# A change to a kernel

A Trainium2 kernel in Tile for eight cores. Each change is traced through the code before it is run; then its result is given, and at the end why.

## The reference

~~~python
import numpy as np
import jax
import jax.numpy as jnp
def _softmax(x, axis=-1):
    return jax.nn.softmax(x, axis=axis)
def _gelu(x):
    return jax.nn.gelu(x, approximate=True)
def _silu(x):
    return jax.nn.silu(x)
def _sigmoid(x):
    return jax.nn.sigmoid(x)
def _layernorm(x, axis=-1, eps=1e-5):
    m = jnp.mean(x, axis=axis, keepdims=True)
    v = jnp.var(x, axis=axis, keepdims=True)
    return (x - m) / jnp.sqrt(v + eps)
def _scatter_add(tgt, idx, src, axis=0):
    return tgt.at[idx].add(src)
def _segment_sum(src, seg, n):
    return jax.ops.segment_sum(src, seg, n)
kernel_name = 'mk_rec_standalone_d1_rec_eca47e'
def setup_float32(seed: int = 0):
    np.random.seed(seed)
    _w = jnp.asarray
    def _rec_inputs():
        import jax
        import jax.numpy as jnp
        _rk = jax.random.key(0)
        r_x = -0.000520686 + 1.00062 * jax.random.normal(jax.random.fold_in(_rk, 1), (4096, 32, 16), jnp.float32)
        return r_x
    r_x = _rec_inputs()
    def _L0_rec_setup():
        import jax, jax.numpy as jnp
        import numpy as np
        EPS = 1e-05
        ROWS, FIELDS, EMB = (4096, 32, 16)
        def _batchnorm(h, gamma, beta):
            mean = jnp.mean(h, axis=(0, 2), keepdims=True)
            var = jnp.var(h, axis=(0, 2), keepdims=True)
            return (h - mean) * jax.lax.rsqrt(var + EPS) * gamma[None, :, None] + beta[None, :, None]
        def _cin_layer(out, x, W, b, gamma, beta):
            r, _, e = x.shape
            h = jnp.einsum('rne,rfe->rnfe', out, x).reshape(r, -1, e)
            h = jnp.einsum('rce,oc->roe', h, W) + b[None, :, None]
            return _batchnorm(h, gamma, beta)
        key = jax.random.key(0)
        k = jax.random.split(key, 5)
        x = jax.random.normal(k[0], (ROWS, FIELDS, EMB), dtype=jnp.float32)
        W1 = jax.random.normal(k[1], (128, 1024), dtype=jnp.float32) * (1.0 / np.sqrt(1024))
        b1 = jax.random.normal(k[2], (128,), dtype=jnp.float32) * 0.01
        W2 = jax.random.normal(k[3], (128, 2048), dtype=jnp.float32) * (1.0 / np.sqrt(2048))
        b2 = jax.random.normal(k[4], (128,), dtype=jnp.float32) * 0.01
        g1 = jnp.ones((128,), jnp.float32)
        beta1 = jnp.zeros((128,), jnp.float32)
        g2 = jnp.ones((128,), jnp.float32)
        beta2 = jnp.zeros((128,), jnp.float32)
        return {'x': x, 'W1': W1, 'b1': b1, 'g1': g1, 'beta1': beta1, 'W2': W2, 'b2': b2, 'g2': g2, 'beta2': beta2}
    _L0_rec_all = _L0_rec_setup()
    _L0_rec_in = {k: v for k, v in _L0_rec_all.items() if k in ('W1', 'b1', 'g1', 'beta1', 'W2', 'b2', 'g2', 'beta2', )}
    del _L0_rec_all
    return {
        "r_x": r_x,
        "L0_rec_W1": _L0_rec_in["W1"],
        "L0_rec_b1": _L0_rec_in["b1"],
        "L0_rec_g1": _L0_rec_in["g1"],
        "L0_rec_beta1": _L0_rec_in["beta1"],
        "L0_rec_W2": _L0_rec_in["W2"],
        "L0_rec_b2": _L0_rec_in["b2"],
        "L0_rec_g2": _L0_rec_in["g2"],
        "L0_rec_beta2": _L0_rec_in["beta2"],
    }
def reference_float32(r_x, L0_rec_W1, L0_rec_b1, L0_rec_g1, L0_rec_beta1, L0_rec_W2, L0_rec_b2, L0_rec_g2, L0_rec_beta2):
    import jax
    import jax.numpy as jnp
    def _L0_rec_ref(x, W1, b1, g1, beta1, W2, b2, g2, beta2):
        import jax, jax.numpy as jnp
        import numpy as np
        EPS = 1e-05
        ROWS, FIELDS, EMB = (4096, 32, 16)
        def _batchnorm(h, gamma, beta):
            mean = jnp.mean(h, axis=(0, 2), keepdims=True)
            var = jnp.var(h, axis=(0, 2), keepdims=True)
            return (h - mean) * jax.lax.rsqrt(var + EPS) * gamma[None, :, None] + beta[None, :, None]
        def _cin_layer(out, x, W, b, gamma, beta):
            r, _, e = x.shape
            h = jnp.einsum('rne,rfe->rnfe', out, x).reshape(r, -1, e)
            h = jnp.einsum('rce,oc->roe', h, W) + b[None, :, None]
            return _batchnorm(h, gamma, beta)
        h1 = _cin_layer(x, x, W1, b1, g1, beta1)
        out, direct1 = (h1[:, :64], h1[:, 64:])
        direct2 = _cin_layer(out, x, W2, b2, g2, beta2)
        agg = jnp.concatenate([direct1, direct2], axis=1)
        return agg.sum(axis=-1)
    y = _L0_rec_ref(r_x, L0_rec_W1, L0_rec_b1, L0_rec_g1, L0_rec_beta1, L0_rec_W2, L0_rec_b2, L0_rec_g2, L0_rec_beta2)
    return y
def setup_inputs():
    return {k: jnp.asarray(v).astype(jnp.bfloat16) for k, v in setup_float32(0).items()}
def reference(**inputs):
    out = reference_float32(**{k: v.astype(jnp.float32) for k, v in inputs.items()})
    return jax.tree.map(lambda v: v.astype(jnp.bfloat16), out)
~~~

## The kernel

This version passes the check below.

~~~python
from concourse import mybir
import concourse.bass as bass
MARKS = (0, 1, 2, 3, 8, 12, 16)
GROUPS = [(0, 1, 3), (0, 4, 3), (1, 4, 3), (2, 4, 3), (4, 5, 1), (3, 4, 3)]
POOL_GROUP = 5
ALL = [list(range(8))]
EPS = 1e-5
NTOK = 65536.0
def input_shard_spec():
    return {"r_x": (("core_a", "core_b", "hbm"), None, None)}
def kernel(tc, ins, outs):
    nc = tc.nc
    bf, f32 = mybir.dt.bfloat16, mybir.dt.float32
    A = mybir.ActivationFunctionType
    O = mybir.AluOpType
    X = mybir.AxisListType.X
    E = mybir.EngineType
    x, out = ins["r_x"], outs[0]
    diffs = set([0])
    for i, j, n in GROUPS:
        for k in range(n):
            d = (MARKS[j + k] - MARKS[i]) % 32
            diffs.add(min(d, 32 - d))
    assert diffs == set(range(17))
    with (
        tc.sbuf_pool(name="cst", bufs=1) as cp,
        tc.sbuf_pool(name="wrk", bufs=1) as wp,
        tc.tile_pool(name="dr", bufs=1, space=bass.MemoryType.DRAM) as dp,
        tc.psum_pool(name="ps", bufs=1) as pp,
        tc.manual_schedule(engines={E.PE, E.DVE, E.Activation, E.Pool, E.SP}),
    ):
        early = tc.sbuf_pool(name="early", bufs=1)
        ep = early.__enter__()
        cnt = [0]
        def psum(shape, dtype, bank):
            cnt[0] += 1
            return pp.tile(shape, dtype, name=f"ps{cnt[0]}", offset=2048 * bank)
        def p1_tile():
            return ep.tile([128, 3, 512], bf, name="p1", tag="p1", bufs=7)
        def psq_tile():
            return ep.tile([128, 1, 512], bf, name="psq", tag="psq", bufs=2)
        spare = {"p1": [p1_tile()], "psq": [psq_tile()]}
        wz = ep.tile([128, 512], bf, name="wz")
        nc.vector.memset(wz[:], 0.0)
        def keep_warm(n, bank):
            pz = psum([128, 512], f32, bank)
            for _ in range(n):
                nc.tensor.matmul(pz[:], lhsT=wz[:, 0:128], rhs=wz[:], start=True, stop=True)
        xs = ep.tile([128, 4, 32, 16], bf, name="xs")
        xv = x.rearrange("(p a) f e -> p a (f e)", a=4)
        w1 = ep.tile([128, 1024], bf, name="w1")
        w2 = ep.tile([128, 2048], bf, name="w2")
        nc.sync.dma_start(out=xs[:, 0].rearrange("p f e -> p (f e)"), in_=xv[:, 0])
        nc.scalar.dma_start(out=xs[:, 1].rearrange("p f e -> p (f e)"), in_=xv[:, 1])
        nc.scalar.dma_start(out=w1[:], in_=ins["L0_rec_W1"][:, :])
        nc.scalar.dma_start(out=w2[:], in_=ins["L0_rec_W2"][:, :])
        nc.sync.dma_start(out=xs[:, 2:4].rearrange("p a f e -> p a (f e)"), in_=xv[:, 2:4])
        warm = cp.tile([128, 1], f32, name="warm")
        nc.vector.memset(warm[:], 1.0)
        nc.scalar.activation(out=warm[:], in_=warm[:], func=A.Sqrt)
        ident = cp.tile([128, 128], bf, name="ident")
        nc.gpsimd.memset(ident[:], 1.0)
        nc.gpsimd.affine_select(out=ident[:], in_=ident[:], compare_op=O.is_equal, fill=0.0, base=0,
                                pattern=[[-1, 128]], channel_multiplier=1)
        perm = ep.tile([128, 6, 4, 32], bf, name="perm")
        idq = ident[:].rearrange("p (q f) -> p q f", q=4)
        for n_, m in enumerate(MARKS[1:]):
            nc.vector.tensor_copy(out=perm[:, n_, :, 0 : 32 - m], in_=idq[:, :, m:32])
            nc.vector.tensor_copy(out=perm[:, n_, :, 32 - m : 32], in_=idq[:, :, 0:m])
        gb_raw = cp.tile([128, 4], bf, name="gb_raw")
        e16 = cp.tile([64, 128], f32, name="e16")
        nc.gpsimd.memset(e16[:], 0.0)
        for i in range(4):
            nc.gpsimd.affine_select(out=e16[:], in_=e16[:], compare_op=O.not_equal, fill=1.0, base=-16 * i,
                                    pattern=[[-1, 16], [0, 8]], channel_multiplier=1)
        mask4 = cp.tile([64, 4], f32, name="mask4")
        nc.gpsimd.memset(mask4[:], 1.0)
        nc.gpsimd.affine_select(out=mask4[:], in_=mask4[:], compare_op=O.is_ge, fill=0.0, base=0,
                                pattern=[[-16, 4]], channel_multiplier=1)
        nc.gpsimd.affine_select(out=mask4[:], in_=mask4[:], compare_op=O.is_ge, fill=0.0, base=15,
                                pattern=[[16, 4]], channel_multiplier=-1)
        m1 = cp.tile([8, 128], bf, name="m1")
        nc.gpsimd.memset(m1[:], 1.0)
        nc.gpsimd.affine_select(out=m1[:], in_=m1[:], compare_op=O.is_equal, fill=0.0, base=0,
                                pattern=[[0, 16], [1, 8]], channel_multiplier=-1)
        m2 = cp.tile([8, 4, 8, 4], bf, name="m2")
        nc.gpsimd.memset(m2[:], 0.0)
        for j in range(4):
            nc.gpsimd.memset(m2[:, j, :, j], -1.0 / NTOK)
        nc.gpsimd.affine_select(out=m2[:], in_=m2[:], compare_op=O.is_equal, fill=0.0, base=0,
                                pattern=[[0, 4], [1, 8], [0, 4]], channel_multiplier=-1)
        we = ep.tile([128, 48, 48], bf, name="we")
        w1v = w1[:].rearrange("o (u v) -> o u v", u=32)
        def wdiag(u0, v0):
            return bass.AP(we.tensor, 48 * u0 + v0, [list(we.ap[0]), [49, 32]])
        wslot, pairs = {}, [None] * 17
        n0 = 1
        for g, (i, j, n) in enumerate(GROUPS):
            for k in range(n):
                half = (MARKS[j + k] - MARKS[i]) % 32 == 16
                wslot[g, k] = 16 if half else n0
                pairs[wslot[g, k]] = (MARKS[i], MARKS[j + k])
                n0 += not half
        pairs[0] = (0, 0)
        wsum = ep.tile([128, 16, 32], bf, name="wsum")
        def weight_sums(g, eng):
            i, j, n = GROUPS[g]
            n -= (g, n - 1) in wslot and wslot[g, n - 1] == 16
            u, v, dv = MARKS[i], MARKS[j], MARKS[j + 1] - MARKS[j] if n > 1 else 1
            a, b = wdiag(u, v), wdiag(v, u)
            a = bass.AP(a.tensor, a.offset, [a.ap[0], [dv, n], [49, 32]])
            b = bass.AP(b.tensor, b.offset, [b.ap[0], [48 * dv, n], [49, 32]])
            eng.tensor_tensor(out=wsum[:, wslot[g, 0] : wslot[g, 0] + n], in0=a, in1=b, op=O.add)
        rt = [ep.tile([128, 6, 512], bf, name=f"rt{a}") for a in range(4)]
        xt = cp.tile([128, 4, 512], bf, name="xt")
        w1t = ep.tile([128, 17, 128], bf, name="w1t")
        def xpose(dst, a):
            for k in range(4):
                for q in range(4):
                    nc.tensor.transpose(dst[32 * q : 32 * q + 32, 128 * k : 128 * k + 128], xs[:, a, :, 4 * k + q], ident[:])
        def rotmm(a, n, bank):
            t = psum([128, 512], f32, bank)
            nc.tensor.matmul(t[:], lhsT=perm[:, n].rearrange("p q f -> p (q f)"), rhs=xt[:, a], start=True, stop=True)
            return rt[a][:, n], t[:]
        xd1 = [None] + [dp.tile([4, 64, 512], bf, name=f"xd1_{a}") for a in range(1, 4)]
        xd2 = [dp.tile([32, 4, 512], bf, name=f"xd2_{a}") for a in range(4)]
        def spread(a):
            for h in range(2):
                nc.sync.dma_start(out=xd1[a][:, 32 * h : 32 * h + 32], in_=xt[:, a])
        def rotate(a):
            nc.sync.dma_start(out=rt[a][:, 0:3], in_=bass.AP(xd1[a].tensor, 512, [[64 * 512, 4], [512, 32], [1, 1536]]))
            for m in (4, 5, 6):
                nc.sync.dma_start(out=rt[a][:, m - 1], in_=xd1[a][:, MARKS[m] : MARKS[m] + 32])
        def write2(a):
            if a < 3:
                nc.sync.dma_start(out=xd2[a][:].rearrange("f q t -> q f t"), in_=xt[:, a])
                return
            for g in range(2):
                nc.sync.dma_start(out=xd2[a][:].rearrange("f q t -> f (q t)").rearrange("f (g q t) -> g q f t", g=2, q=4)[g],
                                  in_=xt[:, a, 256 * g : 256 * g + 256])
        psq0 = ep.tile([128, 1, 512], bf, name="psq0")
        keep_warm(5, 5)
        px = [psum([128, 1024], bf, b) for b in (7, 6)]
        xpose(px[0][:, 0:512], 0)
        nc.vector.tensor_copy(out=xt[:, 0], in_=px[0][:, 0:512])
        nc.vector.tensor_copy(out=we[:, 0:32, 0:32], in_=w1v)
        xpose(px[1][:, 0:512], 1)
        nc.vector.tensor_copy(out=xt[:, 1], in_=px[1][:, 0:512])
        rots = [rotmm(0, n, n) for n in range(4)]
        for n in range(3):
            nc.scalar.copy(out=rots[n][0], in_=rots[n][1])
        nc.vector.tensor_copy(out=we[:, 0:32, 32:48], in_=we[:, 0:32, 0:16])
        nc.vector.tensor_copy(out=we[:, 32:48], in_=we[:, 0:16])
        for g in range(6):
            weight_sums(g, nc.vector if g < 2 else nc.gpsimd)
        xpose(px[1][:, 512:1024], 2)
        nc.vector.tensor_copy(out=xt[:, 2], in_=px[1][:, 512:1024])
        spread(1)
        spread(2)
        rotate(1)
        rotate(2)
        rots.append(rotmm(0, 4, 0))
        rots.append(rotmm(0, 5, 1))
        nc.scalar.copy(out=rots[3][0], in_=rots[3][1])
        nc.vector.tensor_copy(out=rots[5][0], in_=rots[5][1])
        nc.scalar.copy(out=rots[4][0], in_=rots[4][1])
        def rest_of_x():
            xpose(px[0][:, 512:1024], 3)
            nc.scalar.copy(out=xt[:, 3], in_=px[0][:, 512:1024])
            spread(3)
            write2(0)
            for k, nm in enumerate(("g1", "beta1", "g2", "beta2")):
                nc.sync.dma_start(out=gb_raw[:, k : k + 1], in_=ins["L0_rec_" + nm][:].unsqueeze(1))
            rotate(3)
        def xsrc(a, j):
            s = xd2[a][:].rearrange("(f j) q t -> j f q t", j=4)[j]
            return s.rearrange("f q t -> f (q t)").unsqueeze(0).to_broadcast([16, 8, 2048])
        def weights(b):
            pw = psum([128, 4, 128], bf, (4, 5, 4, 5)[b])
            for d in range(4 * b, 4 * b + 4):
                for q in range(4):
                    nc.tensor.transpose(pw[32 * q : 32 * q + 32, d % 4], wsum[:, d] if d else wdiag(0, 0), ident[:])
            nc.scalar.copy(out=w1t[:, 4 * b : 4 * b + 4], in_=pw[:])
        def weights16():
            pw = psum([128, 128], bf, 6)
            for q in range(4):
                nc.tensor.transpose(pw[32 * q : 32 * q + 32], wdiag(*pairs[16]), ident[:])
            nc.scalar.copy(out=w1t[:, 16], in_=pw[:])
        weights(0)
        nc.scalar.activation(out=psq0[:, 0], in_=xt[:, 0], func=A.Square)
        psel = psum([128, 512], f32, 6)
        for j in range(4):
            nc.tensor.matmul(psel[:, 128 * j : 128 * j + 128], lhsT=m1[:], start=True, stop=True,
                             rhs=m2[:, j].rearrange("b f j -> b (f j)").unsqueeze(1).to_broadcast([8, 4, 32]))
        sel = cp.tile([128, 4, 128], bf, name="sel")
        nc.scalar.copy(out=sel[:].rearrange("p j f -> p (j f)"), in_=psel[:])
        stp = [[cp.tile([128, (13, 16)[l]], f32, name=f"stp{l}{k}") for k in range(2)] for l in range(2)]
        st0 = cp.tile([128, 3, 2], f32, name="st0")
        st1 = cp.tile([128, 2, 2], f32, name="st1")
        nc.gpsimd.memset(st0[:], 0.0)
        sdt = [cp.tile([128, 6], f32, name=f"sdt{k}") for k in range(2)]
        for l in range(2):
            nc.gpsimd.memset(stp[l][0][:], 0.0)
            nc.gpsimd.memset(stp[l][1][:], 0.0)
            nc.gpsimd.memset(stp[l][1][:, (12, 15)[l] : (13, 16)[l]], EPS / 8.0)
            nc.gpsimd.memset(sdt[l][:], 0.0)
        nc.gpsimd.memset(sdt[1][64:128, 4:5], EPS / 8.0)
        dup = cp.tile([128, 64], bf, name="dup")
        gb = cp.tile([128, 4], f32, name="gb")
        bn = cp.tile([128, 2], f32, name="bn")
        b16 = cp.tile([128, 2], f32, name="b16")
        bm = cp.tile([64, 4], f32, name="bm")
        def pool_consts():
            nc.gpsimd.tensor_tensor(out=dup[:], in0=ident[:, 0:64], in1=ident[:, 64:128], op=O.add)
            nc.gpsimd.tensor_copy(out=gb[:], in_=gb_raw[:])
            for l in range(2):
                nc.gpsimd.tensor_scalar(out=bn[:, l : l + 1], in0=gb[:, 2 * l + 1 : 2 * l + 2], scalar1=NTOK, scalar2=None, op0=O.mult)
            for l in range(2):
                nc.gpsimd.tensor_scalar(out=b16[:, l : l + 1], in0=gb[:, 2 * l + 1 : 2 * l + 2], scalar1=16.0, scalar2=None, op0=O.mult)
            nc.gpsimd.tensor_scalar(out=bm[:], in0=mask4[:], scalar1=bn[0:64, 0:1], scalar2=None, op0=O.mult)
        zs = {}
        def newz(l, a):
            zs[l, a] = wp.tile([128, 2048], bf, name="z", tag="z", bufs=6)
            return zs[l, a]
        def esum(z, dst, lo, n=2048):
            t = wp.tile([128, 1024], bf, name="tree", tag="tree", bufs=1)
            nc.vector.tensor_tensor(out=t[lo:, 0 : n // 2], in0=z[lo:, 0 : n // 2], in1=z[lo:, n // 2 : n], op=O.add)
            while n > 512:
                n //= 2
                nc.vector.tensor_tensor(out=t[lo:, 0 : n // 2], in0=t[lo:, 0 : n // 2], in1=t[lo:, n // 2 : n], op=O.add)
            nc.vector.tensor_tensor(out=dst, in0=t[lo:, 0:128], in1=t[lo:, 128:256], op=O.add)
        def src(a, m, n):
            return rt[a][:, m - 1 : m - 1 + n] if m else xt[:, a : a + 1]
        def sq(a):
            p = spare["psq"].pop() if spare["psq"] else psq_tile()
            nc.scalar.activation(out=p[:, 0], in_=src(a, 0, 1)[:, 0], func=A.Square)
            return p
        def prod(a, g):
            i, j, n = GROUPS[g]
            eng = nc.gpsimd if g == POOL_GROUP or g == 4 and a in (1, 2) else nc.vector
            p = spare["p1"].pop() if spare["p1"] else p1_tile()
            in0 = src(a, i, 1)
            eng.tensor_tensor(out=p[:, 0:n], in0=in0.to_broadcast([128, n, 512]) if n > 1 else in0,
                              in1=src(a, j, n), op=O.mult)
            return p
        def l1mm(acc, p, d, k, first, last, half=None):
            for q in range(4):
                s = slice(32 * q, 32 * q + 32)
                if half is None:
                    nc.tensor.matmul(acc[q], lhsT=w1t[s, d, :], rhs=p[s, k, :], start=first, stop=last)
                    continue
                for g in range(2):
                    nc.tensor.matmul(acc[q][64 * g : 64 * g + 64, 256 * half : 256 * half + 256],
                                     lhsT=w1t[s, d, 64 * half : 64 * half + 64], rhs=p[s, k, 256 * g : 256 * g + 256],
                                     start=first, stop=last)
        def bank_sum(t, z, dst):
            nc.vector.tensor_scalar(out=z, in0=t, scalar1=1.0, scalar2=0.0, op0=O.mult, op1=O.add, accum_out=dst)
        def bank_id(t, z, dst):
            nc.scalar.activation(out=z, in_=t, func=A.Identity, accum_out=dst)
        def bank_sq(t, dst):
            n = t.shape[1]
            junk = cp.tile([128, 1024], bf, name="junk", tag="junk", bufs=1)
            nc.scalar.activation(out=junk[:, 0:n], in_=t, func=A.Square, scale=1.0 / 256.0, accum_out=dst)
        hx, xx = {}, {}
        def load_x(a, j):
            xx[a, j] = wp.tile([128, 2048], bf, name="xx", tag="xx", bufs=8)
            nc.sync.dma_start(out=xx[a, j][:], in_=xsrc(a, j))
        def load_h(a, i):
            hx[a, i] = wp.tile([128, 2048], bf, name="hx", tag="hx", bufs=8)
            if a < 3:
                nc.sync.dma_start(out=hx[a, i][:],
                                  in_=zs[0, a][16 * i : 16 * i + 16, :].unsqueeze(1).to_broadcast([16, 8, 2048]))
                return
            for g in range(2):
                nc.sync.dma_start(out=hx[a, i][:, 1024 * g : 1024 * g + 1024],
                                  in_=zs[0, a][64 * g + 16 * i : 64 * g + 16 * i + 16, 0:1024].unsqueeze(1).to_broadcast([16, 8, 1024]))
        def load_xh(a, part=slice(0, 8)):
            for f, n in (((load_x, 0), (load_h, 0), (load_x, 1), (load_x, 2), (load_x, 3),
                          (load_h, 1), (load_h, 2), (load_h, 3))[part]):
                f(a, n)
        sqs = {0: psq0}
        for a in range(4):
            bank = 4 * (a % 2)
            if a < 2:
                acc = [psum([128, 1024], f32, bank + 2 * h) for h in range(2)]
                accq = [acc[q // 2][:, 512 * (q % 2) : 512 * (q % 2) + 512] for q in range(4)]
            else:
                accq = [psum([128, 512], f32, bank + q)[:] for q in range(4)]
            if a == 3:
                sta0 = cp.tile([128, 2, 8, 6], f32, name="sta0")
                cm0 = tc.collective(replica_groups=ALL, shared_outs=[sta0[:]], sems=1)
                cc0 = cm0.__enter__()
            ps = {0: prod(a, 0)}
            ps[POOL_GROUP] = prod(a, POOL_GROUP)
            for g in range(1, 5):
                ps[g] = prod(a, g)
            if a in (1, 2):
                t, zp, b = pending
                (bank_id if b == 0 else bank_sum)(t[:], zp[:, 1024:2048], stp[0][0][:, 2 + b : 3 + b])
                bank_sq(t[:], stp[0][1][:, 2 + b : 3 + b])
            half = 0 if a == 3 else None
            l1mm(accq, sqs[a], 0, 0, True, False, half)
            if a == 0:
                weights(1)
                weights16()
            for g in range(6):
                for k in range(GROUPS[g][2]):
                    l1mm(accq, ps[g], wslot[g, k], k, False, g == 5 and k == 2, half)
                if (a, g) == (0, 0):
                    weights(2)
                    weights(3)
                if (a, g) == (0, 1):
                    rest_of_x()
            if a == 3:
                pool_consts()
            for b in {0: (1, 2), 1: (3,)}.get(a, ()):
                sqs[b] = sq(b)
            if a < 3:
                z = newz(0, a)
            if a < 2:
                bank_id(acc[0][:], z[:, 0:1024], stp[0][0][:, a : a + 1])
                bank_sq(acc[0][:], stp[0][1][:, a : a + 1])
                pending = (acc[1], z, a)
            elif a == 2:
                acc2 = accq
        acc3, ps3 = accq, ps
        load_xh(0, slice(0, 5))
        early.__exit__(None, None, None)
        late = tc.tile_pool(name="late", bufs=1, reuse_waits="tile")
        lp = late.__enter__()
        rcv1 = lp.tile([128, 8, 256], bf, name="rcv1")
        rA = lp.tile([128, 8, 384], bf, name="rA")
        rB = lp.tile([128, 8, 128], bf, name="rB")
        ot = lp.tile([128, 8, 4, 192], bf, name="ot")
        P2 = {}
        def prod2(a, c):
            P2[a, c] = lp.tile([128, 2048], bf, name="p2", tag="p2", bufs=16)
            eng = nc.gpsimd if c in ((2, 6, 10, 14), (3, 7, 11, 15), (3, 7, 11, 15), (3, 7, 11))[a] else nc.vector
            eng.tensor_tensor(out=P2[a, c][:], in0=hx[a, c // 4][:], in1=xx[a, c % 4][:], op=O.mult)
        w2v = w2[:].rearrange("o (i p j) -> o i j p", i=4, j=4)
        z2, z3 = zs[0, 2], newz(0, 3)
        s2c = lambda k, q: stp[0][k][:, 4 + q : 5 + q]
        for q in range(4):
            (bank_sum if q else bank_id)(acc2[q], z2[:, 512 * q : 512 * q + 512], s2c(0, q))
            bank_sq(acc2[q], s2c(1, q))
        pw2 = psum([128, 4, 4, 128], bf, 0)
        for i in range(4):
            for j in range(4):
                nc.tensor.transpose(pw2[:, i, j], w2v[:, i, j], ident[:])
        raw = cp.tile([128, 4, 64], f32, name="raw")
        pr = psum([128, 3, 64], f32, 2)
        def row_sums(b):
            for e in range(16):
                nc.tensor.matmul(pr[:, b], lhsT=zs[0, b][:, 128 * e : 128 * e + 128], rhs=ident[:, 64:128], start=e == 0, stop=e == 15)
        row_sums(0)
        row_sums(1)
        for q in range(4):
            t = acc3[q][:, 0:256]
            bank_sum(t, z3[:, 256 * q : 256 * q + 256], stp[0][0][:, 8 + q : 9 + q])
            if q != 1:
                bank_sq(t, st0[:, 2, 1:2] if q == 3 else stp[0][1][:, 8 + q : 9 + q])
        junk2 = cp.tile([128, 256], bf, name="junk2")
        nc.vector.scalar_tensor_tensor(out=junk2[:], in0=z3[:, 256:512], scalar=1.0 / 65536.0, in1=z3[:, 256:512], op0=O.mult, op1=O.mult,
                                       accum_out=st0[:, 1, 1:2])
        l1mm(acc3, sqs[3], 0, 0, True, False, 1)
        for g in range(6):
            for k in range(GROUPS[g][2]):
                l1mm(acc3, ps3[g], wslot[g, k], k, False, g == 5 and k == 2, 1)
        w2t = cp.tile([128, 4, 4, 128], bf, name="w2t")
        nc.scalar.copy(out=w2t[:].rearrange("p i j o -> p (i j o)"), in_=pw2[:].rearrange("p i j o -> p (i j o)"))
        def gather(dst, *parts):
            with tc.collective(replica_groups=ALL, shared_outs=[dst[:]], sems=1) as cc:
                (recv,) = cc.sems
                n = 0
                for o, i in parts:
                    n += cc.remote_dma_broadcast_einops(o, i, remote_sem=recv, repeat="R p f -> S p R f")
                cc.wait_inc(recv, n, acquire=[dst[:]])
        staD = cp.tile([128, 2, 8, 2], f32, name="staD")
        cmd = []
        def stats_out():
            for k in range(2):
                nc.vector.tensor_reduce(out=st0[0:64, 0, k : k + 1], in_=stp[0][k][0:64], op=O.add, axis=X)
                nc.vector.tensor_reduce(out=st0[64:128, 0, k : k + 1], in_=stp[0][k][64:128, 8:12], op=O.add, axis=X)
            n = 0
            for h in range(2):
                n += cc0.remote_dma_broadcast_einops(sta0[0:64, h], st0[64 * h : 64 * h + 64].rearrange("p t k -> p (t k)"),
                                                     remote_sem=cc0.sems[0], repeat="R p f -> S p R f")
            cc0.wait_inc(cc0.sems[0], n, acquire=[sta0[:]])
            cm0.__exit__(None, None, None)
            cmd.append(tc.collective(replica_groups=ALL, shared_outs=[staD[:]], sems=1))
            cmd.append(cmd[0].__enter__())
            return sta0[:].rearrange("p h r (t k) -> p k (h r t)", k=2)
        def stats_in(nm, sta, p):
            tot = cp.tile([128, 2], f32, name=f"tot{nm}")
            nc.vector.tensor_reduce(out=tot[p], in_=sta[p], op=O.add, axis=X)
            v = cp.tile([128, 3], f32, name=f"v{nm}")
            nc.vector.scalar_tensor_tensor(out=v[p, 0:1], in0=tot[p, 0:1], scalar=1.0 / NTOK / NTOK, in1=tot[p, 0:1],
                                           op0=O.mult, op1=O.mult)
            nc.vector.tensor_scalar(out=v[p, 0:1], in0=tot[p, 1:2], scalar1=v[p, 0:1], scalar2=EPS,
                                    op0=O.subtract, op1=O.max)
            nc.scalar.activation(out=v[p, 0:1], in_=v[p, 0:1], func=A.Sqrt)
            if nm == "d":
                nc.vector.tensor_scalar(out=v[p, 2:3], in0=tot[p, 0:1], scalar1=-16.0 / NTOK, scalar2=None, op0=O.mult)
            elif nm == "2":
                nc.vector.tensor_scalar(out=v[p, 2:3], in0=tot[p, 0:1], scalar1=-16.0 / NTOK, scalar2=gb[:, 2:3], op0=O.mult, op1=O.mult)
            nc.vector.reciprocal(out=v[p, 1:2], in_=v[p, 0:1])
            return tot if nm == "h" else v[p, 2:3], v[p, 1:2]
        def affine(nm, mean, rstd, gam, bet16, p=slice(0, 128)):
            ab = cp.tile([128, 2], f32, name=f"ab{nm}")
            nc.vector.tensor_scalar(out=ab[p, 0:1], in0=rstd, scalar1=gam, scalar2=None, op0=O.mult)
            nc.vector.scalar_tensor_tensor(out=ab[p, 1:2], in0=mean, scalar=ab[p, 0:1], in1=bet16,
                                           op0=O.mult, op1=O.add)
            return ab
        for c in range(2):
            P2[0, c] = lp.tile([128, 2048], bf, name="p2", tag="p2", bufs=16)
        def part(eng, c, lo, hi):
            eng.tensor_tensor(out=P2[0, c][:, lo:hi], in0=hx[0, 0][:, lo:hi], in1=xx[0, c][:, lo:hi], op=O.mult)
        part(nc.gpsimd, 0, 0, 1536)
        sta = stats_out()
        part(nc.vector, 0, 1536, 2048)
        part(nc.vector, 1, 0, 1024)
        prod2(0, 2)
        tot, rstd = stats_in("h", sta, slice(0, 64))
        gate = dp.tile([64, 96], f32, name="gate")
        nc.sync.dma_start(out=gate[:], in_=sta0[0:64].rearrange("p h r f -> p (h r f)"))
        load_xh(0, slice(5, 8))
        for a in range(1, 4):
            write2(a)
        load_xh(1)
        sn4 = cp.tile([64, 2, 4], f32, name="sn4")
        nc.vector.tensor_scalar(out=sn4[:, 0], in0=mask4[:], scalar1=rstd, scalar2=gb[0:64, 0:1], op0=O.mult, op1=O.mult)
        pe_ = psum([128, 8], f32, 3)
        nc.tensor.matmul(pe_[:, 0:4], lhsT=e16[:], rhs=sn4[:, 0], start=True, stop=True)
        nc.vector.scalar_tensor_tensor(out=sn4[:, 1], in0=sn4[:, 0], scalar=tot[0:64, 0:1], in1=bm[:], op0=O.mult, op1=O.subtract)
        pe2 = psum([128, 8], f32, 1)
        nc.tensor.matmul(pe2[:, 0:4], lhsT=e16[:], rhs=sn4[:, 1], start=True, stop=True)
        sc = cp.tile([128, 2, 4], f32, name="sc")
        w2s = cp.tile([128, 4, 4, 128], bf, name="w2s")
        w2n = cp.tile([128, 4, 4, 128], bf, name="w2n")
        nc.vector.tensor_scalar(out=w2s[:, 0], in0=w2t[:, 0], scalar1=pe_[:, 0:1], scalar2=None, op0=O.mult)
        nc.scalar.copy(out=sc[:, 0], in_=pe_[:, 0:4])
        nc.scalar.copy(out=sc[:, 1], in_=pe2[:, 0:4])
        row_sums(2)
        for i in range(1, 4):
            nc.scalar.activation(out=w2s[:, i], in_=w2t[:, i], func=A.Copy, scale=sc[:, 0, i : i + 1])
            if i == 1:
                nc.scalar.copy(out=raw[:, 0:3], in_=pr[:])
        for i in range(4):
            nc.scalar.activation(out=w2n[:, i], in_=w2t[:, i], func=A.Copy, scale=sc[:, 1, i : i + 1])
        load_xh(2)
        load_xh(3)
        for q in range(4):
            bank_id(acc3[q][:, 256:512], z3[:, 1024 + 256 * q : 1280 + 256 * q], sdt[0][:, q : q + 1])
            bank_sq(acc3[q][:, 256:512], sdt[1][:, q : q + 1])
        part(nc.vector, 1, 1024, 2048)
        for c in range(3, 16):
            prod2(0, c)
            if c == 11:
                nc.vector.tensor_tensor(out=w2n[:, 0:2], in0=w2n[:, 0:2], in1=w2n[:, 2:4], op=O.add)
                nc.vector.tensor_tensor(out=w2n[:, 0], in0=w2n[:, 0], in1=w2n[:, 1], op=O.add)
        vt = cp.tile([128, 128], bf, name="vt")
        vt3 = cp.tile([128, 128], bf, name="vt3")
        nc.gpsimd.memset(vt3[:], 0.0)
        ones = cp.tile([128, 128], f32, name="ones")
        nc.gpsimd.memset(ones[:], 1.0)
        dg = cp.tile([128, 2, 64], f32, name="dg")
        nc.gpsimd.memset(dg[:], 0.0)
        d2a = cp.tile([128, 384], bf, name="d2a")
        d2b = cp.tile([128, 128], bf, name="d2b")
        def linear(accq, a, start, stop):
            for q in range(4):
                s = slice(32 * q, 32 * q + 32)
                nc.tensor.matmul(accq[q], lhsT=vt[s, :], rhs=xt[s, a, :], start=start, stop=stop)
        def chunk(accq, a, c, q, start, stop):
            nc.tensor.matmul(accq[q], lhsT=w2s[:, c // 4, c % 4, :],
                             rhs=P2[a, c][:, 512 * q : 512 * q + 512], start=start, stop=stop)
        def evac2(acc, a):
            z = newz(1, a)
            nc.scalar.activation(out=z[:], in_=acc[:], func=A.Identity, accum_out=stp[1][0][:, 3 + a : 4 + a])
            nc.scalar.activation(out=acc[:], in_=acc[:], func=A.Square, scale=1.0 / 256.0,
                                 accum_out=stp[1][1][:, 3 + a : 4 + a])
        acc = [psum([128, 512], f32, q) for q in range(4)]
        accq = [t[:] for t in acc]
        for c, q in ((0, 0), (0, 1), (0, 3), (1, 0), (1, 1), (0, 2), (1, 3), (1, 2)):
            chunk(accq, 0, c, q, c == 0, False)
        for c in range(2, 16):
            for q in range(4):
                chunk(accq, 0, c, q, False, False)
            if c == 12:
                pv = psum([128, 128], f32, 4)
                for k in range(4):
                    nc.tensor.matmul(pv[:], lhsT=sel[:, k, :], rhs=w2n[:, 0, k, :], start=k == 0, stop=k == 3)
                nc.scalar.copy(out=vt[:], in_=pv[:])
                nc.scalar.copy(out=vt3[96:128], in_=pv[96:128])
                pr = psum([128, 64], f32, 5)
                for e in range(8):
                    nc.tensor.matmul(pr[:], lhsT=z3[:, 1024 + 128 * e : 1152 + 128 * e], rhs=dup[:], start=e == 0, stop=e == 7)
                nc.scalar.copy(out=raw[:, 3], in_=pr[:])
        linear(accq, 0, False, True)
        z = newz(1, 0)
        for q in range(4):
            bank_id(accq[q], z[:, 512 * q : 512 * q + 512], stp[1][0][:, q : q + 1])
            bank_sq(accq[q], stp[1][1][:, q : q + 1])
        std = cp.tile([128, 2], f32, name="std")
        for k in range(2):
            nc.vector.tensor_reduce(out=sdt[k][64:128, 5:6], in_=stp[0][k][64:128, 0:8], op=O.add, axis=X)
        for k in range(2):
            nc.vector.tensor_reduce(out=std[:, k : k + 1], in_=sdt[k][:], op=O.add, axis=X)
        for c in range(16):
            prod2(1, c)
            if c == 3:
                n = 0
                for h, o in enumerate((64, 0)):
                    n += cmd[1].remote_dma_broadcast_einops(staD[64:128, h], std[o : o + 64], remote_sem=cmd[1].sems[0], repeat="R p f -> S p R f")
                cmd[1].wait_inc(cmd[1].sems[0], n, acquire=[staD[:]])
                cmd[0].__exit__(None, None, None)
        ov = out.rearrange("(r p a) c -> p r (a c)", r=8, p=128)
        for a in range(1, 4):
            if a < 3:
                acc = psum([128, 2048], f32, 4 * (a % 2))
                accq = [acc[:, 512 * q : 512 * q + 512] for q in range(4)]
            else:
                units = [(256 * u, 256) for u in range(7)] + [(1792, 128), (1920, 128)]
                acc3 = [psum([128, n], f32, (4 + b) % 8) for b, (lo, n) in enumerate(units)]
                accq = [t[:] for t in acc3]
            if a == 1:
                linear(accq, a, True, False)
            elif a == 2:
                pass
            else:
                def unit_linear(us):
                    for u in us:
                        lo, n = units[u]
                        q, o = lo // 256 % 4, lo // 1024 * 256 + lo % 256
                        nc.tensor.matmul(accq[u], lhsT=vt[32 * q : 32 * q + 32, :], rhs=xt[32 * q : 32 * q + 32, 3, o : o + n],
                                         start=True, stop=False)
                def unit_chunk(u, c):
                    lo, n = units[u]
                    nc.tensor.matmul(accq[u], lhsT=w2s[:, c // 4, c % 4, :], rhs=P2[3, c][:, lo : lo + n],
                                     start=False, stop=c == 15)
                unit_linear(range(4))
            if a < 3:
                for c in range(16):
                    for q in range(4):
                        chunk(accq, a, c, q, a == 2 and c == 0, a == 1 and c == 15)
                    if (a, c) == (2, 9):
                        pb = psum([128, 2, 64], f32, 4)
                        nc.tensor.matmul(pb[:].rearrange("p k c -> p (k c)"), lhsT=ones[:], rhs=dg[:].rearrange("p k c -> p (k c)"),
                                         start=True, stop=True)
                        nc.scalar.copy(out=dg[:], in_=pb[:])
                if a == 2:
                    linear(accq, a, False, True)
                for c in range(6):
                    prod2(a + 1, c)
                if a == 1:
                    totd, rstdd = stats_in("d", staD[:].rearrange("p h r k -> p k (h r)"), slice(64, 128))
                    abd = affine("d", totd, rstdd, gb[64:128, 0:1], b16[64:128, 0:1], slice(64, 128))
                    for k in range(2):
                        nc.vector.tensor_scalar(out=dg[64:128, k], in0=ident[64:128, 64:128], scalar1=abd[64:128, k : k + 1],
                                                scalar2=None, op0=O.mult)
                evac2(acc, a)
                for c in range(6, 16):
                    if c == 6:
                        esum(zs[1, a - 1], d2a[:, 128 * (a - 1) : 128 * a], 0)
                    prod2(a + 1, c)
            else:
                esum(zs[1, 2], d2a[:, 256:384], 0)
                nc.vector.tensor_scalar(out=d2a[:], in0=d2a[:], scalar1=gb[:, 2:3], scalar2=None, op0=O.mult)
                gather(rA, (rA[:], d2a[:]))
                snd1 = cp.tile([128, 256], bf, name="snd1")
                s4 = snd1[:].rearrange("p (a c) -> p a c", a=4)
                nc.vector.tensor_tensor(out=raw[:], in0=raw[:], in1=dg[:, 0:1].to_broadcast([128, 4, 64]), op=O.mult)
                nc.vector.tensor_tensor(out=s4, in0=raw[:], in1=dg[:, 1:2].to_broadcast([128, 4, 64]), op=O.add)
                gather(rcv1, (rcv1[:], snd1[:]))
                nc.gpsimd.tensor_copy(out=ot[:, :, :, 0:64], in_=rcv1[:].rearrange("p r (a c) -> p r a c", a=4))
                z = newz(1, 3)
                t = wp.tile([128, 1024], bf, name="tree", tag="tree", bufs=1)
                for u, (lo, n) in enumerate(units):
                    if u == 0:
                        for c in range(16):
                            for v in range(4):
                                unit_chunk(v, c)
                    if u == 4:
                        unit_linear(range(4, 8))
                    if u == 8:
                        nc.tensor.matmul(accq[8], lhsT=vt3[:], rhs=xt[:, 3, 384:512], start=True, stop=False)
                    if u > 3:
                        for c in range(16):
                            unit_chunk(u, c)
                    bank_sum(acc3[u][:], z[:, lo : lo + n], stp[1][0][:, 6 + u : 7 + u] if u < 8 else st1[:, 1, 0:1])
                    if u < 8:
                        bank_sq(acc3[u][:], stp[1][1][:, 6 + u : 7 + u])
                    else:
                        zu = z[:, lo : lo + n]
                        nc.vector.scalar_tensor_tensor(out=junk2[:, 0:n], in0=zu, scalar=1.0 / 65536.0, in1=zu, op0=O.mult, op1=O.mult,
                                                       accum_out=st1[:, 1, 1:2])
                    if u == 7:
                        for k in range(2):
                            nc.vector.tensor_reduce(out=st1[:, 0, k : k + 1], in_=stp[1][k][:], op=O.add, axis=X)
                    w = n
                    d = z[:, lo : lo + n]
                    while w > 128:
                        w //= 2
                        e = t[:, 512 - w : 512]
                        nc.vector.tensor_tensor(out=e, in0=d[:, 0:w], in1=d[:, w : 2 * w], op=O.add)
                        d = e
                    if u == 0:
                        nc.vector.tensor_copy(out=t[:, 0:128], in_=d)
                    else:
                        nc.vector.tensor_tensor(out=d2b[:] if u == 8 else t[:, 0:128], in0=t[:, 0:128], in1=d, op=O.add)
        nc.vector.tensor_scalar(out=d2b[:], in0=d2b[:], scalar1=gb[:, 2:3], scalar2=None, op0=O.mult)
        sta1 = cp.tile([128, 8, 4], f32, name="sta1")
        with tc.collective(replica_groups=ALL, shared_outs=[sta1[:], rB[:]], sems=2) as cc:
            n0 = cc.remote_dma_broadcast_einops(sta1[:], st1[:].rearrange("p t k -> p (t k)"), remote_sem=cc.sems[0], repeat="R p f -> S p R f")
            n1 = cc.remote_dma_broadcast_einops(rB[:], d2b[:], remote_sem=cc.sems[1], repeat="R p f -> S p R f")
            cc.wait_inc(cc.sems[0], n0, acquire=[sta1[:]])
            cc.wait_inc(cc.sems[1], n1, acquire=[rB[:]])
        mean, rstd = stats_in("2", sta1[:].rearrange("p r (t k) -> p k (r t)", k=2), slice(0, 128))
        shift = cp.tile([128, 1], f32, name="shift")
        nc.vector.scalar_tensor_tensor(out=shift[:], in0=mean, scalar=rstd, in1=b16[:, 1:2], op0=O.mult, op1=O.add)
        def scale(t):
            nc.vector.tensor_scalar(out=t, in0=t, scalar1=rstd, scalar2=shift[:], op0=O.mult, op1=O.add)
        bank = [0]
        def turn(r, lo, hi, copy):
            pt = psum([128, 4, 128], bf, (5 + bank[0] % 4) % 8)
            bank[0] += 1
            for a in range(lo, hi):
                nc.tensor.transpose(pt[:, a], rA[:, r, 128 * a : 128 * a + 128] if a < 3 else rB[:, r], ident[:])
            copy(out=ot[:, r, lo:hi, 64:192], in_=pt[:, lo:hi])
            nc.sync.dma_start(out=ov[:, r, 192 * lo : 192 * hi], in_=ot[:, r, lo:hi].rearrange("p a c -> p (a c)"))
        scale(rA[:, 0, 0:256])
        nc.scalar.activation(out=rA[:, 0, 256:384], in_=rA[:, 0, 256:384], func=A.Identity, scale=rstd, bias=shift[:])
        turn(0, 0, 2, nc.scalar.copy)
        scale(rB[:, 0:2])
        turn(0, 2, 4, nc.scalar.copy)
        scale(rA[:, 1])
        scale(rA[:, 2:4])
        scale(rB[:, 2:4])
        turn(1, 0, 4, nc.vector.tensor_copy)
        for r in range(2, 8):
            turn(r, 0, 4, nc.scalar.copy)
            if r in (2, 4):
                scale(rA[:, r + 2 : r + 4])
                scale(rB[:, r + 2 : r + 4])
        late.__exit__(None, None, None)
~~~

## The check

Each version is built for the chip and then run in the instruction-level simulator with its race detector on. The run must end, and the outputs must be finite and agree with the reference within bounds. A version can fail by a data race, a semaphore race, a deadlock, NaN or inf, wrong values, a read of memory that it has not written, or a refusal by the build. The simulator fills memory that was never written with NaN and refuses most reads of bytes that still belong to an earlier tile. Tile gives a tile its slot at its first write; tiles of one tag take their slots in the order in which the code first writes them, while other ready work may be reordered; a deadlock over slots is found when the kernel is built.

## Change 1, to the kernel above

~~~diff
--- before.py
+++ after.py
@@ -143,9 +143,10 @@
         px = [psum([128, 1024], bf, b) for b in (7, 6)]
         xpose(px[0][:, 0:512], 0)
         nc.vector.tensor_copy(out=xt[:, 0], in_=px[0][:, 0:512])
-        nc.vector.tensor_copy(out=we[:, 0:32, 0:32], in_=w1v)
         xpose(px[1][:, 0:512], 1)
         nc.vector.tensor_copy(out=xt[:, 1], in_=px[1][:, 0:512])
+        spread(1)
+        nc.vector.tensor_copy(out=we[:, 0:32, 0:32], in_=w1v)
         rots = [rotmm(0, n, n) for n in range(4)]
         for n in range(3):
             nc.scalar.copy(out=rots[n][0], in_=rots[n][1])
@@ -155,7 +156,6 @@
             weight_sums(g, nc.vector if g < 2 else nc.gpsimd)
         xpose(px[1][:, 512:1024], 2)
         nc.vector.tensor_copy(out=xt[:, 2], in_=px[1][:, 512:1024])
-        spread(1)
         spread(2)
         rotate(1)
         rotate(2)
@@ -296,7 +296,11 @@
                 ps[g] = prod(a, g)
             if a in (1, 2):
                 t, zp, b = pending
-                (bank_id if b == 0 else bank_sum)(t[:], zp[:, 1024:2048], stp[0][0][:, 2 + b : 3 + b])
+                if b == 0:
+                    bank_sum(t[:], zp[:, 1024:2048], stp[0][0][:, 2:3])
+                else:
+                    bank_id(t[:, 0:512], zp[:, 1024:1536], stp[0][0][:, 3:4])
+                    bank_sum(t[:, 512:1024], zp[:, 1536:2048], stp[0][0][:, 12:13])
                 bank_sq(t[:], stp[0][1][:, 2 + b : 3 + b])
             half = 0 if a == 3 else None
             l1mm(accq, sqs[a], 0, 0, True, False, half)
~~~

### Trace

1. The hunks in order.
 - Hunk 1 moves the DVE copy `we[:, 0:32, 0:32]` behind the `xt[:, 1]` copy and puts `spread(1)` before it.
 - Hunk 2 removes the later `spread(1)`, so it is issued once.
 - Hunk 3 changes the sums over `pending`. For b = 0 (at a = 1) the sum moves from ScalarE to VectorE, into column 2. For b = 1 (at a = 2) it splits into columns 0:512 on ScalarE, into column 3, and 512:1024 on VectorE, into column 12 of `stp[0][0]`.

2. Does `spread(1)` read bytes not yet written? It reads `xt[:, 1]`, whose only writer is the copy from `px[1][:, 0:512]`, one line above. It fills `xd1[1]` halves 0:32 and 32:64, and `rotate(1)` reads them afterwards. The sync queue sees spread 1, spread 2, rotate 1, rotate 2, as before. Closed by that preceding copy.

3. Is `we` still complete before use? VectorE now writes `xt[:, 0]`, `xt[:, 1]`, `we[:, 0:32, 0:32]`, then the wraps 32:48. `weight_sums` and `weights(0)` come later. The moved copy needs only the `w1` load, and the transposes into `px[1]` need only `xs` and `ident`. No cycle forms.

4. b = 0: does VectorE wait on something behind it? `pending` is `acc[1]` of a = 0, banks 2 and 3. Its matmuls need the products of a = 0, `w1t` and `sqs[0]`, all issued before the products of a = 1. The products of a = 1 take `p1` slots freed by those same matmuls. The sum follows, and banks 0 to 3 are next written at a = 2. It closes without a loop.

5. b = 1: do two engines meet in one PSUM bank? `t` is `acc[1]` of a = 1, banks 6 and 7: 512 fp32 are 2048 bytes, so ScalarE reads bank 6 and VectorE bank 7. The Trainium skill's PSUM page says different banks run clean. `bank_sq` then reads both banks on ScalarE; Tile orders that against VectorE's read of bank 7. fp32 PSUM inputs and bf16 SBUF outputs are legal there. Outputs 1024:1536 and 1536:2048 of `zp` are disjoint.

6. Is column 12 free? `stp[0][0]` has 13 columns, 0 to 12. Columns 0 and 1 hold the first halves, 2 and 3 the pending halves, 4 to 7 a = 2, 8 to 11 a = 3. `EPS / 8.0` in column 12 goes to `stp[0][1]`, not `stp[0][0]`; the latter holds 0 there from its memset. The write is in bounds.

7. Who reads column 12? `stats_out` reduces `stp[0][k][0:64]` over all 13 columns, so channels 0 to 63 get it. For partitions 64:128 it takes `stp[0][k][64:128, 8:12]`: at a = 3, half 0, those partitions hold channels 0 to 63 of the second token group. The direct channels 64 to 127 are gathered later by `in_=stp[0][k][64:128, 0:8]` into `sdt[k][64:128, 5:6]`, plus `sdt` columns 0 to 3. Column 12 on partitions 64:128 is in neither range.

8. How much is lost? Column 12 carries 512 of the 8192 tokens per core, 1/16 of the sum, while `stats_in("d")` still divides by the full `NTOK`. The square sum in `stp[0][1]` column 3 stays whole. The mean of h is about the sum of 32 diagonal weights of deviation 1/32, so typically 0.18 against a deviation of h near 1. The mean is wrong by about 0.011, and `-16.0 / NTOK` turns that into a constant shift of about 0.18 per direct1 channel, larger in some. Outputs there have deviation about 4, so the error is about 4 percent of that block and 2.5 percent of the whole. It is finite and systematic, above bf16 rounding of typical values.

9. Does `raw` or z suffer too? `row_sums(1)` reads `zs[0, 1]` whole, and both halves of z are written. Only the statistic is wrong.

10. Weighing: ordering, banks and slots close. The certain fault on every schedule is that the 64:128 half of column 12 reaches no reduction, which shifts 64 of the 192 output columns. The bounds are not printed, so an allowance looser than a few percent could hide it. The forecast is wrong values, with that reservation.

Verdict before the run: it gives wrong values (chance of passing: 32 in 100).

### Result

The version gave wrong values.

~~~text
AssertionError: relative error 2.545276e-02 > 2e-2
assert 0.02545276121287933 < 0.02
~~~

## Trying a fix

Step 7 found it: `stp[0][0][64:128, 12:13]` reaches no reduction. The message's relative error 2.545276e-02 against 2e-2 fits step 8's estimate of 2.5 percent. Widening the reduction would take in columns 8 to 11; `sdt[0]` column 4 is zero and already summed, so it can carry the value.

~~~diff
--- before.py
+++ after.py
@@ -506,4 +506,5 @@
             bank_id(accq[q], z[:, 512 * q : 512 * q + 512], stp[1][0][:, q : q + 1])
             bank_sq(accq[q], stp[1][1][:, q : q + 1])
+        nc.vector.tensor_copy(out=sdt[0][64:128, 4:5], in_=stp[0][0][64:128, 12:13])
         std = cp.tile([128, 2], f32, name="std")
         for k in range(2):
~~~

The sum over `sdt[0][:]` now counts columns 0 to 7 and 12 of `stp[0][0]` for the direct channels, all 8192 tokens per core. `EPS / 8.0` lies in `sdt[1]`, so nothing is overwritten. The copy keeps its partitions, follows the column's writer on VectorE and precedes the sum. The failing run reached the comparison, so a hidden race or deadlock is unlikely; the one risk is a second error below the first. Chance of passing: 95 in 100.

The patched version passed the check.

The run confirms the cause: with column 12 of partitions 64:128 in the direct sum, the check passes; the version was not run on a chip. The patch cures the fault and keeps every hunk of the change, at the price of one small VectorE copy. One count before the run is loose: columns 0 to 7 and 12 of `stp[0][0]` hold 6144 of the 8192 tokens. The other 2048, those of a = 3, are in `sdt[0]` columns 0 to 3, half on partitions 0:64 and half on 64:128; both halves of `std` are sent, and the receivers add them. Adding column 12 into column 3 on partitions 64:128, ahead of the `0:8` reduction, would also do. No run tested the moved `spread(1)` alone.

## Why change 1 failed

The fault is a partial sum written where one of its two readers does not look. A statistics tile whose partition ranges are reduced over different columns needs each partial sum counted exactly once for each range, directly or, as in the patch, through a copy. The rule comes from the code; the arithmetic would be wrong on a chip too. The earlier kernel kept this whole sum in column 3, inside both `stp[0][k][0:64]` and `stp[0][k][64:128, 0:8]`.

The trace in hindsight. Step 7 decided it by finding the readers of partitions 64:128, and step 8's estimate agrees with the message. One slip off the path, in step 4: "The products of a = 1 take `p1` slots freed by those same matmuls" holds for five of six; `bufs=7` against six groups leaves the first a seventh slot. The open doubt in step 10, the unprinted bound, is settled: it is 2e-2, and the error passed it by little. Steps 2, 3 and 5, and the conclusion of step 4, fit the patched version, which keeps the moved `spread(1)` and the split over two banks and passes.

To carry over. When a partial sum is split and its new half gets another column of a statistics tile, check the reductions over that tile, per partition range, to see that the new column is counted exactly once, directly or through a copy.
